# A change to a kernel

A Trainium2 kernel in raw Bass. Each change is traced through the code before it is run; then its result is given, and at the end why.

## The inputs

The reference program's inputs, by name, type and shape:

~~~text
r_dense_features: float32 [512, 128]
ids: int32 [512, 26]
tbl_0: float32 [1000, 128]
tbl_1: float32 [12500, 128]
tbl_2: float32 [1000, 128]
tbl_3: float32 [12500, 128]
tbl_4: float32 [1000, 128]
tbl_5: float32 [1250, 128]
tbl_6: float32 [12500, 128]
tbl_7: float32 [12500, 128]
tbl_8: float32 [125000, 128]
tbl_9: float32 [12500, 128]
tbl_10: float32 [12500, 128]
tbl_11: float32 [12500, 128]
tbl_12: float32 [1250, 128]
tbl_13: float32 [1000, 128]
tbl_14: float32 [1250, 128]
tbl_15: float32 [12500, 128]
tbl_16: float32 [1000, 128]
tbl_17: float32 [1000, 128]
tbl_18: float32 [12500, 128]
tbl_19: float32 [1250, 128]
tbl_20: float32 [1000, 128]
tbl_21: float32 [1000, 128]
tbl_22: float32 [1000, 128]
tbl_23: float32 [1000, 128]
tbl_24: float32 [1000, 128]
tbl_25: float32 [1000, 128]
W_top1: float32 [607, 512]
b_top1: float32 [512]
W_top2: float32 [512, 256]
b_top2: float32 [256]
W_top3: float32 [256, 1]
~~~

## The kernel

This version passes the check below. Lines that stand in the diff are not repeated here, as marked.

~~~python
from contextlib import ExitStack
import concourse.bass as bass
from concourse import mybir
B = 512
D = 128
VOCAB = [1000, 12500, 1000, 12500, 1000, 1250, 12500, 12500, 125000, 12500, 12500, 12500, 1250, 1000,
         1250, 12500, 1000, 1000, 12500, 1250, 1000, 1000, 1000, 1000, 1000, 1000]
NT = len(VOCAB)
F = NT + 1
P = 128
T = B // P
QS = 32
SLOTS = P // 4
# ... lines 14 to 43 stand in the diff
    ITEMS += [("hot", _i)] + AFTER_HOT[_i]
ITEMS += [("group", _t, _g) for _t in range(1, T) for _g in range(NG)]
BANKS, _turned = [], 0
# ... lines 47 to 61 stand in the diff
    return ITEMS.index(("hot", i)) + 1
def zs_done(t, c):
    if t < T - 1:
        return len(WHOLE) * (t + 1)
    return len(WHOLE) * t + PIECES_READ[c]
def pair_rows():
    rows = []
    for f in range(F):
        for k in range(1, SHIFTS + 1):
# ... lines 71 to 77 stand in the diff
    with ExitStack() as ctx:
        def sb(name, shape, dt=fp32):
            return ctx.enter_context(nc.sbuf_tensor(name, shape, dt))
        def pb(name, shape):
            return ctx.enter_context(nc.psum_tensor(name, shape, fp32))
        def sem(name):
# ... lines 84 to 134 stand in the diff
        s_lo = sem("s_lo")
        s_onehot = sem("s_onehot")
        s_tr = sem("s_tr")
        s_act = sem("s_act")
# ... lines 139 to 145 stand in the diff
        s_l1 = sem("s_l1")
# ... lines 147 to 195 stand in the diff
            kind, *which = ITEMS[n]
# ... lines 197 to 236 stand in the diff
                    copy_here(item)
# ... lines 238 to 303 stand in the diff
                if i:
# ... lines 305 to 322 stand in the diff
                    without_first(i, 1)
                    compare(i, range(HR))
                for h, half in enumerate(HALVES):
                    dve.wait_ge(s_mid, 2 * i + h + 1)
# ... lines 327 to 372 stand in the diff
            def bank_free(n):
                if BANKS[n] in BANKS[:n]:
                    last = max(m for m in range(n) if BANKS[m] == BANKS[n])
# ... lines 376 to 388 stand in the diff
                        if k % (HR // 2) == 0:
# ... lines 390 to 396 stand in the diff
                pe.wait_ge(s_dense, 16)
                for t in range(T):
                    last = nc.tensor.transpose(p_tr[0][:, t * P : (t + 1) * P], dense_rows[:, t, :], eye)
                last.then_inc(s_tr, 1)
# ... lines 401 to 420 stand in the diff
            pe.wait_ge(s_small, 16)
            for i in range(HOT):
                pick_hot(i)
                for kind, *which in AFTER_HOT[i]:
                    if kind == "dense":
# ... lines 426 to 515 stand in the diff
    from concourse.bass_utils import run_bass_kernel_spmd as run
    nc = bacc.Bacc("TRN2", target_bir_lowering=False, num_devices=1)
    arrays = {}
    def given(name, a):
        a = np.ascontiguousarray(a)
        arrays[name] = a
        return nc.dram_tensor(name, a.shape, mybir.dt.from_np(a.dtype), kind="ExternalInput").ap()
    w1 = np.asarray(inputs["W_top1"])
# ... lines 524 to 531 stand in the diff
        given("hot_ids", np.asarray(inputs["ids"])[:, HOT_TABLES].T),
# ... lines 533 to 540 stand in the diff
~~~

## The check

Each version is built for the chip and then run in the instruction-level simulator with its race detector on. The run must end, and the outputs must be finite and agree with the reference within bounds. A version can fail by a data race, a semaphore race, a deadlock, NaN or inf, wrong values, a read of memory that it has not written, or a refusal by the build. The simulator fills memory that was never written with NaN and refuses most reads of bytes that still belong to an earlier tile.

## Change 1, to the kernel above

~~~diff
--- before.py
+++ after.py
@@ -14,30 +14,33 @@
 H1, H2 = 512, 256
 N1, N2 = H1 // P, H2 // P
 WARM = 12
-HOT_FROM = [0, 0, 0, 0, 0, 0, 0, 3]
-HOT = len(HOT_FROM)
+HOT = 9
 HOT_ROWS = min(VOCAB)
 HR = 8
 HP = HOT_ROWS // HR
 HALVES = [slice(0, HR // 2), slice(HR // 2, HR)]
+HA = HP // 16 * 16
+RAWS = 3
+LANDED = 32
 HOT_TABLES = [i for i in range(NT) if VOCAB[i] == HOT_ROWS][:HOT]
 TABLES = HOT_TABLES + [i for i in range(NT) if i not in HOT_TABLES]
 FEATURES = [0] + [1 + i for i in TABLES]
-NG = 6
-FIRST_GATHERED = [sum(t >= start for start in HOT_FROM) for t in range(T)]
-STARTS = [[first, first + 4, first + 8, first + 12, first + 16, NT - 1, NT] for first in FIRST_GATHERED]
-GROUPS = [[range(starts[g], starts[g + 1]) for g in range(NG)] for starts in STARTS]
+GATHERED = NT - HOT
+GROUPS = [range(a, min(a + 4, NT)) for a in range(HOT, NT, 4)]
+NG = len(GROUPS)
 SHIFTS = (F - 1) // 2
 ZROWS = F + SHIFTS
 PAIRS = F * SHIFTS
 PC = 3
 KP = PAIRS // PC
 PF = F // PC
+GRAM_PARTS = 8
+PART = SLOTS // GRAM_PARTS
 WHOLE = [(0, F, 0), (F, ZROWS, 0)]
 SECOND_END = 2 * PF + SHIFTS
 PIECES = [(0, PF, 0), (PF + 1, F, PF + 1), (F, SECOND_END, 0), (SECOND_END, ZROWS, SECOND_END - F)]
 PIECES_READ = [1, 3, 4]
-TURNS = [1, 2, 3, 3, 4, 5]
+TURNS = [1, 2, 4, 5, 6, 7]
 AFTER_HOT = [[("dense",)] * (_i == 0) + [("group", 0, _g) for _g in range(NG) if TURNS[_g] == _i] for _i in range(HOT)]
 ITEMS = []
 for _i in range(HOT):
@@ -47,15 +50,12 @@
 for _item in ITEMS:
     BANKS.append(2 + _item[1] % 2 if _item[0] == "hot" else _turned % 2)
     _turned += _item[0] != "hot"
-FILL = [[(0,), (1,), (2, 3), (4,), (), (), (5,)]] + [[(), (0,), (1, 2), (3,), (), (), (4, 5)]] * (T - 3)
-FILL += [[(), (0,), (1, 2), (), (3,), (4, 5), ()], [()] * 7]
-BY_VECTOR = [(), (2, 3, 5)] + [(1, 2, 5)] * (T - 2)
-EYE, HOT_ROW, W3, B1, B2 = 0, P, P + HR, P + HR + N2, P + HR + N2 + N1
-PACKED = B2 + N2
+BY_VECTOR = [(), (1, 3), (1, 3), (1, 3)]
+FILL = [[(0, 1), (2, 3), (4,), ()], [(), (0, 1, 2), (3, 4), ()], [(), (0, 1), (2,), (3, 4)]]
+EYE, HOT_ROW, B1 = 0, P, P + HR
+PACKED = B1 + N1
 def by_vector(item):
     return item[0] == "group" and item[2] in BY_VECTOR[item[1]]
-def hot_columns(i):
-    return slice(HOT_FROM[i] * P, B)
 def copies(n, vector):
     return sum(by_vector(x) == vector for x in ITEMS[: n + 1])
 def hot_done(i):
@@ -71,7 +71,7 @@
             lo, hi = sorted((FEATURES[f], FEATURES[(f + k) % F]))
             rows.append(D + lo * F - lo * (lo + 1) // 2 + hi - lo - 1)
     return rows
-def build(nc, dense, ids, hot_ids, tables, w1, w2, packed, out):
+def build(nc, dense, ids, hot_ids, tables, w1, w2, b2, w3, packed, out, ids_half):
     fp32, bf16, fp16, i32 = mybir.dt.float32, mybir.dt.bfloat16, mybir.dt.float16, mybir.dt.int32
     ALU = mybir.AluOpType
     ACT = mybir.ActivationFunctionType
@@ -84,51 +84,60 @@
             return ctx.enter_context(nc.semaphore(name))
         idx = sb("idx", [P, T, NT], i32)
         dense_rows = sb("dense_rows", [P, T, D])
-        rows = sb("rows", [P, T, NT - FIRST_GATHERED[0], D])
+        rows = sb("rows", [P, T, GATHERED, D])
         xt = sb("xt", [D, T, P, F])
+        xd = sb("xd", [D, T, P])
         small = sb("small", [P, PACKED])
         eye = small[:, EYE : EYE + P]
         hot_row = small[0:HP, HOT_ROW : HOT_ROW + HR]
-        w3s = small[:, W3 : W3 + N2]
         b1s = small[:, B1 : B1 + N1]
-        b2s = small[:, B2 : B2 + N2]
-        ids32 = [sb(f"ids32{i}", [HP, B], i32) for i in range(2)]
-        idb = [sb(f"idb{i}", [HP, B], fp16) for i in range(2)]
-        raw = [sb(f"raw{i}", [HP, HR, D]) for i in range(2)]
+        ids32 = sb("ids32", [P, B], i32)
+        ids_rows = sb("ids_rows", [HOT, B], i32)
+        ids16 = sb("ids16", [HOT, B], fp16)
+        idb = sb("idb", [P, HOT, B], fp16)
+        raw = [sb(f"raw{i}", [HP, HR, D]) for i in range(RAWS)]
         rest = sb("rest", [HP, HR, D])
         parts = [sb(f"parts{i}", [HP, 3, HR, D], bf16) for i in range(2)]
         onehot = [sb(f"onehot{i}", [HP, HR, B], bf16) for i in range(2)]
         idle = sb("idle", [P, 512], bf16)
         zs = sb("zs", [P, ZROWS * QS])
-        flat = sb("flat", [P, PAIRS])
         pairs = sb("pairs", [KP, PC, P])
         w1s = sb("w1s", [P, 2 + PC, H1])
         w1d = sb("w1d", [P, H1])
         w2s = sb("w2s", [P, N1, H2])
+        ones = sb("ones", [1, P])
+        b2s = sb("b2s", [1, H2])
+        w3s = sb("w3s", [P, H2])
         h1 = sb("h1", [P, N1, P])
-        h2 = sb("h2", [P, N2, P])
-        y = sb("y", [1, B])
+        weighted = sb("weighted", [P, H2])
+        y = sb("y", [P, T])
         p_tr = [pb(f"p_tr{i}", [P, 512]) for i in range(2)]
         p_gram = pb("p_gram", [P, SLOTS * QS])
         p_pair = pb("p_pair", [P, 512])
         p_h1 = [pb(f"p_h1{i}", [P, 512]) for i in range(2)]
         p_h2 = pb("p_h2", [P, 512])
-        p_h2s = [p_h2[:, 0:P], p_pair[:, 3 * P : 4 * P]]
         p_items = p_tr + p_h1
         p_last_pairs = [p_pair, p_tr[0], p_tr[1]]
         s_ids = sem("s_ids")
-        s_hot_ids = [sem(f"s_hot_ids{i}") for i in range(2)]
+        s_first_ids = sem("s_first_ids")
+        s_ids_rows = sem("s_ids_rows")
+        s_ids16 = sem("s_ids16")
+        s_ids_half = sem("s_ids_half")
+        s_idb = [sem(f"s_idb{i}") for i in range(3)]
+        s_first_idb = sem("s_first_idb")
         s_dense = sem("s_dense")
         s_small = sem("s_small")
-        s_w1 = sem("s_w1")
+        s_w1d_in = sem("s_w1d_in")
+        s_w1p = sem("s_w1p")
         s_w2 = sem("s_w2")
-        s_raw = [sem(f"s_raw{i}") for i in range(2)]
+        s_w3 = sem("s_w3")
+        s_first_raw = [sem(f"s_first_raw{h}") for h in range(2)]
+        s_raw = [sem(f"s_raw{i}") for i in range(RAWS)]
         s_rows = [[sem(f"s_rows{t}_{g}") for g in range(NG)] for t in range(T)]
         s_idle = sem("s_idle")
+        s_ones = sem("s_ones")
         s_clear = sem("s_clear")
         s_w1d = sem("s_w1d")
-        s_idb0 = sem("s_idb0")
-        s_idb = sem("s_idb")
         s_hi = sem("s_hi")
         s_rest = sem("s_rest")
         s_mid = sem("s_mid")
@@ -139,7 +148,6 @@
         s_dve = sem("s_dve")
         s_gram = sem("s_gram")
         s_zs = sem("s_zs")
-        s_flat = sem("s_flat")
         s_pt = sem("s_pt")
         s_pairs = sem("s_pairs")
         s_pairs_dve = sem("s_pairs_dve")
@@ -147,49 +155,61 @@
         s_h1a = sem("s_h1a")
         s_h1b = sem("s_h1b")
         s_l2 = sem("s_l2")
-        s_h2a = sem("s_h2a")
-        s_h2b = sem("s_h2b")
-        s_l3 = sem("s_l3")
         s_y = sem("s_y")
         s_out = sem("s_out")
         block = ctx.enter_context(nc.Block())
+        def raw_landed(i):
+            return s_raw[i % RAWS], LANDED * (i // RAWS + (i % RAWS != 0))
         @block.sync
         def _(sp):
             def load_hot(i):
                 table = tables[HOT_TABLES[i]].rearrange("(p k) d -> p k d", k=HR)
-                sp.dma_start(raw[i % 2][:, :, :], table).then_inc(s_raw[i % 2], 16)
-            def load_ids(i):
-                sp.dma_start(ids32[i % 2][:, :], hot_ids[i : i + 1, :].to_broadcast([HP, B])).then_inc(s_hot_ids[i % 2], 16)
+                for part in (slice(0, HA), slice(HA, HP)):
+                    sp.dma_start(raw[i % RAWS][part, :, :], table[part, :, :]).then_inc(s_raw[i % RAWS], 16)
+            def spread_ids(a, b):
+                rows_of = bass.AP(ids_half.tensor, ids_half.offset + a * B, [[0, P], [B, b - a], [1, B]])
+                return sp.dma_start(idb[:, a:b, :], rows_of)
             sp.dma_start(idx[:, :, :], ids.rearrange("(t p) f -> p t f", p=P)).then_inc(s_ids, 16)
-            load_ids(0)
-            load_hot(0)
-            load_ids(1)
+            first = tables[HOT_TABLES[0]].rearrange("(p k) d -> p k d", k=HR)
+            for h, half in enumerate(HALVES):
+                for part in (slice(0, HA), slice(HA, HP)):
+                    sp.dma_start(raw[0][part, half, :], first[part, half, :]).then_inc(s_first_raw[h], 16)
+            sp.wait_ge(s_ids16, 1)
+            sp.dma_start(ids_half, ids16[:, :]).then_inc(s_ids_half, 16)
             load_hot(1)
+            sp.wait_ge(s_ids_half, 16)
+            spread_ids(1, 2).then_inc(s_idb[0], 16)
             sp.dma_start(dense_rows[:, :, :], dense.rearrange("(t p) d -> p t d", p=P)).then_inc(s_dense, 16)
-            for i in range(2, HOT):
-                if i == 2:
-                    sp.wait_ge(s_idb0, 1)
-                else:
-                    sp.wait_ge(s_idb, i - 2)
-                load_ids(i)
-                sp.wait_ge(s_hi, 2 * (i - 1))
-                sp.wait_ge(s_rest, 2 * (i - 1))
+            spread_ids(2, 4).then_inc(s_idb[1], 16)
+            load_hot(2)
+            spread_ids(4, HOT).then_inc(s_idb[2], 16)
+            w1_pairs = w1[2 * D :, :].rearrange("(c p) n -> p c n", p=KP)
+            w2_rows = w2.rearrange("(k p) n -> p k n", p=P)
+            for i in range(RAWS, HOT):
+                sp.wait_ge(s_hi, 2 * (i - RAWS + 1))
+                sp.wait_ge(s_rest, 2 * (i - RAWS + 1))
                 load_hot(i)
-                if i == 2:
-                    sp.dma_start(w1s[:, 0:2, :], w1[0 : 2 * D, :].rearrange("(k p) n -> p k n", p=D)).then_inc(s_w1, 16)
-                    sp.dma_start(w1s[0:KP, 2 : 2 + PC, :], w1[2 * D :, :].rearrange("(c p) n -> p c n", p=KP)).then_inc(s_w1, 16)
-                    sp.dma_start(w2s[:, :, :], w2.rearrange("(k p) n -> p k n", p=P)).then_inc(s_w2, 16)
+                if i == RAWS:
+                    sp.dma_start(w1s[:, 0:2, :], w1[0 : 2 * D, :].rearrange("(k p) n -> p k n", p=D)).then_inc(s_w1d_in, 16)
+                elif i <= RAWS + PC:
+                    c = i - RAWS - 1
+                    sp.dma_start(w1s[0:KP, 2 + c, :], w1_pairs[:, c, :]).then_inc(s_w1p, 16)
+                elif i == RAWS + PC + 1:
+                    sp.dma_start(w2s[:, :, :], w2_rows).then_inc(s_w2, 16)
+            columns = out.rearrange("(t p) o -> p (t o)", p=P)
+            sp.wait_ge(s_y, T - 1)
+            sp.dma_start(columns[:, 0 : T - 1], y[:, 0 : T - 1]).then_inc(s_out, 16)
             sp.wait_ge(s_y, T)
-            sp.dma_start(out.rearrange("b o -> o b"), y[:, :]).then_inc(s_out, 16)
-            sp.wait_ge(s_out, 16)
+            sp.dma_start(columns[:, T - 1 : T], y[:, T - 1 : T]).then_inc(s_out, 16)
+            sp.wait_ge(s_out, 32)
         @block.gpsimd
         def _(pool):
             pool.wait_ge(s_ids, 16)
             for t in range(T):
                 for g in range(NG):
-                    for j in GROUPS[t][g]:
+                    for j in GROUPS[g]:
                         pool.indirect_dma_start(
-                            rows[:, t, j - FIRST_GATHERED[0], :], None, tables[TABLES[j]],
+                            rows[:, t, j - HOT, :], None, tables[TABLES[j]],
                             bass.IndirectOffsetOnAxis(ap=idx[:, t, j : j + 1], axis=0),
                         ).then_inc(s_rows[t][g], 16)
         def copy_out(copy, n):
@@ -197,40 +217,43 @@
             bank = p_items[BANKS[n]]
             if kind == "group":
                 t, g = which
-                size, f = len(GROUPS[t][g]), 1 + GROUPS[t][g][0]
+                size, f = len(GROUPS[g]), 1 + GROUPS[g][0]
                 dst = xt[:, t, :, f : f + size].rearrange("d b f -> d f b")
                 return copy(dst, bank[:, 0 : size * P].rearrange("d (f b) -> d f b", f=size))
-            f, t0 = (1 + which[0], HOT_FROM[which[0]]) if which else (0, 0)
-            return copy(xt[:, t0:, :, f], bank[:, t0 * P :].rearrange("d (t b) -> d t b", b=P))
+            f = 1 + which[0] if which else 0
+            return copy(xt[:, :, :, f], bank[:, :].rearrange("d (t b) -> d t b", b=P))
         @block.scalar
         def _(act):
+            act.dma_start(ids_rows[:, :], hot_ids).then_inc(s_ids_rows, 16)
+            act.dma_start(ids32[:, :], hot_ids[0:1, :].to_broadcast([P, B])).then_inc(s_first_ids, 16)
             act.dma_start(small[:, :], packed).then_inc(s_small, 16)
             def copy_here(item):
                 n = ITEMS.index(item)
                 if not by_vector(item):
                     act.wait_ge(s_tr, n + 1)
+                    if item == ("dense",):
+                        nc.scalar.copy(xd[:, :, :], p_items[BANKS[n]][:, :].rearrange("d (t b) -> d t b", b=P))
                     copy_out(nc.scalar.copy, n).then_inc(s_act, 1)
-            def ids_out(i):
-                act.wait_ge(s_hot_ids[i % 2], 16 * (i // 2 + 1))
-                if i >= 2:
-                    act.wait_ge(s_onehot, HR * (i - 1))
-                nc.scalar.copy(idb[i % 2][:, hot_columns(i)], ids32[i % 2][:, hot_columns(i)]).then_inc(s_idb, 1)
             def first_part(i):
-                act.wait_ge(s_raw[i % 2], 16 * (i // 2 + 1))
+                if i:
+                    act.wait_ge(*raw_landed(i))
                 if i >= 2:
                     act.wait_ge(s_tr, hot_done(i - 2))
-                for half in HALVES:
-                    nc.scalar.copy(parts[i % 2][:, 0, half, :], raw[i % 2][:, half, :]).then_inc(s_hi, 1)
+                for h, half in enumerate(HALVES):
+                    if i == 0:
+                        act.wait_ge(s_first_raw[h], LANDED)
+                    nc.scalar.copy(parts[i % 2][:, 0, half, :], raw[i % RAWS][:, half, :]).then_inc(s_hi, 1)
             def second_part(i):
                 for h, half in enumerate(HALVES):
                     act.wait_ge(s_rest, 2 * i + h + 1)
                     nc.scalar.copy(parts[i % 2][:, 1, half, :], rest[:, half, :]).then_inc(s_mid, 1)
             first_part(0)
+            act.dma_start(w3s[:, :], w3.to_broadcast([P, H2])).then_inc(s_w3, 16)
+            act.dma_start(b2s[:, :], b2).then_inc(s_w3, 16)
             second_part(0)
             for i in range(HOT):
                 if i + 1 < HOT:
                     first_part(i + 1)
-                    ids_out(i + 1)
                     second_part(i + 1)
                 copy_here(("hot", i))
                 for item in AFTER_HOT[i]:
@@ -238,66 +261,48 @@
             act.wait_ge(s_small, 16)
             for t in range(T):
                 def fill(step):
-                    for g in FILL[t][step]:
-                        copy_here(("group", t + 1, g))
-                def pick(c, end):
-                    z = zs[:, :]
-                    shift = 1 if t == T - 1 and c == 0 else QS
-                    z = bass.AP(z.tensor, z.offset + shift + c * PF * (QS + 1), [z.ap[0], [QS + 1, (end - c) * PF], [shift, SHIFTS]])
-                    act.wait_ge(s_zs, zs_done(t, end - 1))
-                    if t:
-                        act.wait_ge(s_pt, t)
-                    once = flat[:, c * KP : end * KP].rearrange("p (f k) -> p f k", k=SHIFTS)
-                    nc.scalar.copy(once, z).then_inc(s_flat, 1)
+                    if t < T - 1:
+                        for g in FILL[t][step]:
+                            copy_here(("group", t + 1, g))
                 fill(0)
                 fill(1)
+                if t:
+                    act.wait_ge(s_l1, N1 * t)
                 if t < T - 1:
-                    pick(0, PC)
-                    fill(2)
                     act.wait_ge(s_pt, t + 1)
-                    if t:
-                        act.wait_ge(s_l1, 2 * t)
                     for a, b in ((0, 1), (1, PC)):
                         turned = p_pair[0:KP, a * P : b * P].rearrange("p (c b) -> p c b", b=P)
                         nc.scalar.copy(pairs[:, a:b, :], turned).then_inc(s_pairs, 1)
                 else:
-                    def pairs_out(c):
+                    for c in (0, 2):
                         act.wait_ge(s_pt, t + c + 1)
                         nc.scalar.copy(pairs[:, c, :], p_last_pairs[c][0:KP, 0:P]).then_inc(s_pairs, 1)
-                    act.wait_ge(s_l1, 2 * t)
-                    pick(0, 1)
-                    pairs_out(0)
-                    pick(1, 2)
-                    pick(2, 3)
-                    pairs_out(2)
-                fill(3)
-                act.wait_ge(s_l1, 2 * t + 1)
-                if t:
-                    act.wait_ge(s_l2, 2 * t)
+                fill(2)
                 for n in range(N1 // 2):
+                    act.wait_ge(s_l1, N1 * t + n + 1)
+                    if t:
+                        act.wait_ge(s_l2, t)
                     nc.scalar.activation(h1[:, n, :], p_h1[0][:, n * P : (n + 1) * P], ACT.Relu,
                                          bias=b1s[:, n : n + 1]).then_inc(s_h1a, 1)
-                fill(4)
-                fill(5)
-                act.wait_ge(s_l2, 2 * t + 1)
-                if t:
-                    act.wait_ge(s_l3, t)
-                nc.scalar.activation(h2[:, 0, :], p_h2s[0], ACT.Relu, bias=b2s[:, 0:1]).then_inc(s_h2a, 1)
-                fill(6)
+                fill(3)
         @block.vector
         def _(dve):
             nc.vector.memset(idle[:, :], 0.0).then_inc(s_idle, 1)
+            nc.vector.memset(ones[:, :], 1.0).then_inc(s_ones, 1)
+            dve.wait_ge(s_ids_rows, 16)
+            nc.vector.tensor_copy(ids16[:, :], ids_rows[:, :]).then_inc(s_ids16, 1)
+            dve.wait_ge(s_first_ids, 16)
+            nc.vector.tensor_copy(idb[0:HP, 0, :], ids32[0:HP, :]).then_inc(s_first_idb, 1)
             dve.wait_ge(s_small, 16)
             def compare(i, ks):
-                if i:
-                    dve.wait_ge(s_idb, i)
-                else:
-                    dve.wait_ge(s_idb0, 1)
+                if i == 0:
+                    dve.wait_ge(s_first_idb, 1)
+                else:
+                    dve.wait_ge(s_idb[(i > 1) + (i > 3)], 16)
                 if i >= 2:
                     dve.wait_ge(s_tr, hot_done(i - 2))
-                cols = hot_columns(i)
                 for k in ks:
-                    nc.vector.tensor_scalar(onehot[i % 2][:, k, cols], idb[i % 2][:, cols], hot_row[:, k : k + 1], None,
+                    nc.vector.tensor_scalar(onehot[i % 2][:, k, :], idb[0:HP, i, :], hot_row[:, k : k + 1], None,
                                             ALU.is_equal).then_inc(s_onehot, 1)
             def without_first(i, h):
                 dve.wait_ge(s_hi, 2 * i + h + 1)
@@ -305,18 +310,17 @@
                     dve.wait_ge(s_mid, 2 * i)
                     dve.wait_ge(s_lo, 2 * i)
                 half = HALVES[h]
-                nc.vector.tensor_sub(rest[:, half, :], raw[i % 2][:, half, :], parts[i % 2][:, 0, half, :]).then_inc(s_rest, 1)
-            dve.wait_ge(s_hot_ids[0], 16)
-            nc.vector.tensor_copy(idb[0][:, :], ids32[0][:, :]).then_inc(s_idb0, 1)
+                nc.vector.tensor_sub(rest[:, half, :], raw[i % RAWS][:, half, :], parts[i % 2][:, 0, half, :]).then_inc(s_rest, 1)
             for i in range(HOT):
                 if i == HOT // 2:
                     nc.vector.memset(p_gram[:, :], 0.0).then_inc(s_clear, 1)
-                    dve.wait_ge(s_w1, 32)
+                if i == HOT - 2:
+                    dve.wait_ge(s_w1d_in, 16)
                     nc.vector.tensor_add(w1d[:, :], w1s[:, 0, :], w1s[:, 1, :]).then_inc(s_w1d, 1)
                 if i == 0:
-                    compare(i, range(HR - 2))
+                    compare(i, range(HR // 2))
                     without_first(i, 0)
-                    compare(i, range(HR - 2, HR))
+                    compare(i, range(HR // 2, HR))
                     without_first(i, 1)
                 else:
                     without_first(i, 0)
@@ -327,46 +331,45 @@
                     dve.wait_ge(s_rest, 2 * i + h + 1)
                     nc.vector.tensor_sub(parts[i % 2][:, 2, half, :], rest[:, half, :], parts[i % 2][:, 1, half, :]).then_inc(s_lo, 1)
             def results_out(t):
-                row = y[:, t * P : (t + 1) * P].rearrange("o (s q) -> o q s", q=4)
-                dve.wait_ge(s_l3, t + 1)
-                nc.vector.tensor_copy(row, p_h2[0:1, N2 * P : (N2 + 1) * P].rearrange("o (q s) -> o q s", q=4)).then_inc(s_y, 1)
+                dve.wait_ge(s_l2, t + 1)
+                nc.vector.scalar_tensor_tensor(weighted[:, :], p_h2[:, 0:H2], 0.0, w3s[:, :], ALU.max, ALU.mult,
+                                               accum_out=y[:, t : t + 1]).then_inc(s_y, 1)
             for t in range(T):
                 def fill(step):
-                    for g in FILL[t][step]:
-                        item = ("group", t + 1, g)
-                        n = ITEMS.index(item)
-                        if by_vector(item):
-                            dve.wait_ge(s_tr, n + 1)
-                            copy_out(nc.vector.tensor_copy, n).then_inc(s_dve, 1)
+                    if t < T - 1:
+                        for g in FILL[t][step]:
+                            item = ("group", t + 1, g)
+                            n = ITEMS.index(item)
+                            if by_vector(item):
+                                dve.wait_ge(s_tr, n + 1)
+                                copy_out(nc.vector.tensor_copy, n).then_inc(s_dve, 1)
                 z = zs[:, :].rearrange("p (g f) -> p g f", f=QS)
                 gram = p_gram[:, :].rearrange("p (s g) -> p g s", g=QS)
+                fill(0)
+                if t == T - 1:
+                    results_out(t - 1)
                 dve.wait_ge(s_gram, t + 1)
                 if t:
-                    dve.wait_ge(s_flat, t)
+                    dve.wait_ge(s_pt, t)
                 for a, b, g in WHOLE if t < T - 1 else PIECES:
                     nc.vector.transpose(z[:, a:b, :], gram[:, g : g + b - a, :]).then_inc(s_zs, 1)
-                if t == T - 1:
+                if t == 0:
+                    dve.wait_ge(s_w3, 32)
+                elif t < T - 1:
+                    results_out(t - 1)
+                else:
                     dve.wait_ge(s_pt, t + 2)
-                    dve.wait_ge(s_l1, 2 * t)
+                    dve.wait_ge(s_l1, N1 * t)
                     nc.vector.tensor_copy(pairs[:, 1, :], p_last_pairs[1][0:KP, 0:P]).then_inc(s_pairs_dve, 1)
-                    results_out(t - 1)
-                for step in (0, 1, 2, 3):
-                    fill(step)
-                dve.wait_ge(s_l1, 2 * t + 2)
-                if t:
-                    dve.wait_ge(s_l2, 2 * t)
+                fill(1)
+                fill(2)
                 for n in range(N1 // 2, N1):
+                    dve.wait_ge(s_l1, N1 * t + n + 1)
+                    if t:
+                        dve.wait_ge(s_l2, t)
                     nc.vector.tensor_scalar(h1[:, n, :], p_h1[1][:, (n - 2) * P : (n - 1) * P], b1s[:, n : n + 1], 0.0,
                                             ALU.add, ALU.max).then_inc(s_h1b, 1)
-                fill(4)
-                fill(5)
-                dve.wait_ge(s_l2, 2 * t + 2)
-                if t:
-                    dve.wait_ge(s_l3, t)
-                nc.vector.tensor_scalar(h2[:, 1, :], p_h2s[1], b2s[:, 1:2], 0.0, ALU.add, ALU.max).then_inc(s_h2b, 1)
-                fill(6)
-                if t < T - 2:
-                    results_out(t)
+                fill(3)
             results_out(T - 1)
         @block.tensor
         def _(pe):
@@ -376,13 +379,12 @@
                     vector = by_vector(ITEMS[last])
                     pe.wait_ge(s_dve if vector else s_act, copies(last, vector))
             def features_copied(t):
-                n = max(ITEMS.index(("group", t, NG - 1)), *(ITEMS.index(("hot", i)) for i in range(HOT) if HOT_FROM[i] <= t))
+                n = max(ITEMS.index(("group", t, NG - 1)), ITEMS.index(("hot", HOT - 1)))
                 pe.wait_ge(s_act, copies(n, False))
                 if copies(n, True):
                     pe.wait_ge(s_dve, copies(n, True))
             def pick_hot(i):
                 n = ITEMS.index(("hot", i))
-                cols = hot_columns(i)
                 bank_free(n)
                 for j, made in enumerate((s_hi, s_mid, s_lo)):
                     for k in range(HR):
@@ -390,7 +392,7 @@
                             pe.wait_ge(made, 2 * i + 1 + k // (HR // 2))
                         if j == 0:
                             pe.wait_ge(s_onehot, HR * i + k + 1)
-                        last = nc.tensor.matmul(p_items[BANKS[n]][:, cols], parts[i % 2][:, j, k, :], onehot[i % 2][:, k, cols],
+                        last = nc.tensor.matmul(p_items[BANKS[n]][:, :], parts[i % 2][:, j, k, :], onehot[i % 2][:, k, :],
                                                 start=j == k == 0, stop=j == 2 and k == HR - 1)
                 last.then_inc(s_tr, 1)
             def turn_dense():
@@ -401,20 +403,59 @@
             def turn_group(t, g):
                 n = ITEMS.index(("group", t, g))
                 bank_free(n)
-                pe.wait_ge(s_rows[t][g], 16 * len(GROUPS[t][g]))
-                for m, j in enumerate(GROUPS[t][g]):
-                    last = nc.tensor.transpose(p_items[BANKS[n]][:, m * P : (m + 1) * P], rows[:, t, j - FIRST_GATHERED[0], :], eye)
+                pe.wait_ge(s_rows[t][g], 16 * len(GROUPS[g]))
+                for m, j in enumerate(GROUPS[g]):
+                    last = nc.tensor.transpose(p_items[BANKS[n]][:, m * P : (m + 1) * P], rows[:, t, j - HOT, :], eye)
                 last.then_inc(s_tr, 1)
-            def layer1(t, k, outputs=range(N1)):
-                for n in outputs:
-                    if k == 0:
-                        w, x = w1d[:, n * P : (n + 1) * P], xt[:, t, :, 0].rearrange("d (s q) -> d q s", q=4)
+            def gram(t, part):
+                if part == 0:
+                    features_copied(t)
+                    if t:
+                        pe.wait_ge(s_zs, zs_done(t - 1, PC - 1))
                     else:
-                        w, x = w1s[0:KP, 1 + k, n * P : (n + 1) * P], pairs[:, k - 1, :]
-                    last = nc.tensor.matmul(p_h1[n // 2][:, n % 2 * P : (n % 2 + 1) * P], w, x, start=k == 0 and n % 2 == 0, stop=k == PC,
-                                            skip_group_check=True)
-                    if k == PC and n % 2:
-                        last.then_inc(s_l1, 1)
+                        pe.wait_ge(s_clear, 1)
+                for s in range(part * PART, (part + 1) * PART):
+                    for q in range(4):
+                        x = xt[:, t, q * SLOTS + s, :]
+                        last = nc.tensor.matmul(p_gram[q * QS : q * QS + F, s * QS : s * QS + F], x, x, start=True, stop=True)
+                if part == GRAM_PARTS - 1:
+                    last.then_inc(s_gram, 1)
+            def layer1_dense(t):
+                if t:
+                    pe.wait_ge(s_h1a, 2 * t)
+                    pe.wait_ge(s_h1b, 2 * t)
+                else:
+                    pe.wait_ge(s_w1d, 1)
+                for n in range(N1):
+                    nc.tensor.matmul(p_h1[n // 2][:, n % 2 * P : (n % 2 + 1) * P], w1d[:, n * P : (n + 1) * P], xd[:, t, :],
+                                     start=n % 2 == 0, stop=False, skip_group_check=True)
+            def turn_pairs(t, c, bank):
+                z = zs[:, :]
+                shift = 1 if t == T - 1 and c == 0 else QS
+                z = bass.AP(z.tensor, z.offset + shift + c * PF * (QS + 1), [z.ap[0], [QS + 1, PF], [shift, SHIFTS]])
+                pe.wait_ge(s_zs, zs_done(t, c))
+                return nc.tensor.transpose(bank, z, eye)
+            def layer1(n, c):
+                last = nc.tensor.matmul(p_h1[n // 2][:, n % 2 * P : (n % 2 + 1) * P], w1s[0:KP, 2 + c, n * P : (n + 1) * P],
+                                        pairs[:, c, :], start=False, stop=c == PC - 1, skip_group_check=True)
+                if c == PC - 1:
+                    last.then_inc(s_l1, 1)
+            def layer2_bias(t):
+                if t == 0:
+                    pe.wait_ge(s_w2, 16)
+                    pe.wait_ge(s_w3, 32)
+                    pe.wait_ge(s_ones, 1)
+                else:
+                    pe.wait_ge(s_y, t)
+                nc.tensor.matmul(p_h2[:, 0:H2], ones[:, :], b2s[:, :], start=True, stop=False)
+            def layer2(t, k):
+                if k < N1 // 2:
+                    pe.wait_ge(s_h1a, 2 * t + k + 1)
+                else:
+                    pe.wait_ge(s_h1b, 2 * t + k - 1)
+                last = nc.tensor.matmul(p_h2[:, 0:H2], h1[:, k, :], w2s[:, k, :], start=False, stop=k == N1 - 1)
+                if k == N1 - 1:
+                    last.then_inc(s_l2, 1)
             pe.wait_ge(s_idle, 1)
             for _ in range(WARM):
                 nc.tensor.matmul(p_h1[0][:, :], idle[:, 0:P], idle[:, :], start=True, stop=True)
@@ -426,90 +467,85 @@
                         turn_dense()
                     else:
                         turn_group(*which)
-            def turn_pairs(c, bank):
-                return nc.tensor.transpose(bank[0:KP, :], flat[:, c * KP : (c + 1) * KP], eye)
-            def layer3(t):
-                for k, made in enumerate((s_h2a, s_h2b)):
-                    pe.wait_ge(made, t + 1)
-                    last = nc.tensor.matmul(p_h2[0:1, N2 * P : (N2 + 1) * P], w3s[:, k : k + 1], h2[:, k, :],
-                                            start=k == 0, stop=k == N2 - 1)
-                last.then_inc(s_l3, 1)
             for t in range(T):
                 def fill(step):
-                    for g in FILL[t][step]:
-                        turn_group(t + 1, g)
-                fill(0)
-                features_copied(t)
-                if t:
-                    pe.wait_ge(s_zs, zs_done(t - 1, PC - 1))
-                else:
-                    pe.wait_ge(s_clear, 1)
-                for s in range(SLOTS):
-                    for q in range(4):
-                        x = xt[:, t, 4 * s + q, :]
-                        last = nc.tensor.matmul(p_gram[q * QS : q * QS + F, s * QS : s * QS + F], x, x, start=True, stop=True)
-                last.then_inc(s_gram, 1)
-                if t:
-                    pe.wait_ge(s_h1a, 2 * t)
-                    pe.wait_ge(s_h1b, 2 * t)
-                else:
-                    pe.wait_ge(s_w1d, 1)
-                    pe.wait_ge(s_act, copies(ITEMS.index(("hot", HOT - 1)), False))
-                fill(1)
-                layer1(t, 0)
-                fill(2)
-                if t:
+                    if t < T - 1:
+                        for g in FILL[t][step]:
+                            turn_group(t + 1, g)
+                if t == 0:
+                    for part in range(GRAM_PARTS):
+                        gram(0, part)
+                        if part == GRAM_PARTS // 4:
+                            fill(0)
+                    layer1_dense(0)
+                    fill(1)
+                else:
+                    if t == T - 1:
+                        layer2(t - 1, 2)
+                        layer2(t - 1, 3)
+                        for part in range(GRAM_PARTS // 2):
+                            gram(t, part)
+                        layer1_dense(t)
+                        for part in range(GRAM_PARTS // 2, GRAM_PARTS):
+                            gram(t, part)
+                        layer2_bias(t)
+                    else:
+                        layer2(t - 1, 2)
+                        layer2(t - 1, 3)
+                        layer1_dense(t)
+                        fill(1)
+                if t < T - 1:
+                    if t:
+                        pe.wait_ge(s_pairs, 2 * t)
+                    for c in range(PC):
+                        last = turn_pairs(t, c, p_pair[0:KP, c * P : (c + 1) * P])
+                    last.then_inc(s_pt, 1)
+                    fill(2)
+                    ahead = t + 1 < T - 1
+                    if t == 0:
+                        pe.wait_ge(s_w1p, 16 * PC)
+                    pe.wait_ge(s_pairs, 2 * t + 1)
+                    for n in range(N1):
+                        layer1(n, 0)
+                        if ahead and n == 1:
+                            gram(t + 1, 0)
+                    pe.wait_ge(s_pairs, 2 * t + 2)
+                    for n in range(N1):
+                        if ahead:
+                            gram(t + 1, n + 1)
+                        for c in range(1, PC):
+                            layer1(n, c)
+                    fill(3)
+                    if ahead:
+                        gram(t + 1, 5)
+                    layer2_bias(t)
+                    layer2(t, 0)
+                    if ahead:
+                        gram(t + 1, 6)
+                    layer2(t, 1)
+                    if ahead:
+                        gram(t + 1, 7)
+                else:
                     pe.wait_ge(s_pairs, 2 * t)
-                pe.wait_ge(s_flat, t + 1)
-                if t < T - 1:
-                    for c in range(PC):
-                        last = turn_pairs(c, p_pair[:, c * P : (c + 1) * P])
-                    last.then_inc(s_pt, 1)
-                    fill(3)
+                    turn_pairs(t, 0, p_last_pairs[0][0:KP, 0:P]).then_inc(s_pt, 1)
                     pe.wait_ge(s_pairs, 2 * t + 1)
-                    layer1(t, 1)
+                    layer1(0, 0)
+                    turn_pairs(t, 1, p_last_pairs[1][0:KP, 0:P]).then_inc(s_pt, 1)
+                    layer1(1, 0)
+                    turn_pairs(t, 2, p_last_pairs[2][0:KP, 0:P]).then_inc(s_pt, 1)
+                    layer1(2, 0)
+                    layer1(3, 0)
+                    pe.wait_ge(s_pairs_dve, 1)
+                    for n in range(N1):
+                        layer1(n, 1)
                     pe.wait_ge(s_pairs, 2 * t + 2)
-                else:
-                    turn_pairs(0, p_last_pairs[0][:, 0:P]).then_inc(s_pt, 1)
-                    layer3(t - 1)
-                    pe.wait_ge(s_pairs, 2 * t + 1)
-                    layer1(t, 1, [0])
-                    pe.wait_ge(s_flat, t + 2)
-                    turn_pairs(1, p_last_pairs[1][:, 0:P]).then_inc(s_pt, 1)
-                    layer1(t, 1, [1])
-                    pe.wait_ge(s_flat, t + 3)
-                    turn_pairs(2, p_last_pairs[2][:, 0:P]).then_inc(s_pt, 1)
-                    layer1(t, 1, range(2, N1))
-                for n in range(N1):
-                    for c in range(1, PC):
-                        if t == T - 1 and n == 0:
-                            if c == 1:
-                                pe.wait_ge(s_pairs_dve, 1)
-                            else:
-                                pe.wait_ge(s_pairs, 2 * t + c)
-                        layer1(t, 1 + c, [n])
-                fill(4)
-                if t == 0:
-                    pe.wait_ge(s_w2, 16)
-                else:
-                    pe.wait_ge(s_y, t)
-                def layer2(k, n):
-                    return nc.tensor.matmul(p_h2s[n], w2s[:, k, n * P : (n + 1) * P], h1[:, k, :], start=k == 0, stop=k == N1 - 1)
-                for k in range(N1 // 2):
-                    pe.wait_ge(s_h1a, 2 * t + k + 1)
-                    for n in range(N2):
-                        layer2(k, n)
-                fill(5)
-                for n in range(N2):
-                    for k in range(N1 // 2, N1):
-                        if n == 0:
-                            pe.wait_ge(s_h1b, 2 * t + k - 1)
-                        last = layer2(k, n)
-                    last.then_inc(s_l2, 1)
-                fill(6)
-                if t < T - 2:
-                    layer3(t)
-            layer3(T - 1)
+                    layer1(0, 2)
+                    layer1(1, 2)
+                    layer1(2, 2)
+                    layer2(t, 0)
+                    layer1(3, 2)
+                    for k in range(1, N1):
+                        layer2(t, k)
 def kernel(**inputs):
     import numpy as np
     import concourse.bacc as bacc
@@ -524,8 +560,7 @@
     order = list(range(D)) + list(range(w1.shape[0] - D, w1.shape[0])) + pair_rows()
     rows = np.zeros((P, HR), np.float32)
     rows[:HP] = np.arange(HOT_ROWS).reshape(HP, HR)
-    by_tile = [np.asarray(inputs[x]).reshape(-1, P).T for x in ("W_top3", "b_top1", "b_top2")]
-    packed = np.concatenate([np.eye(P, dtype=np.float32), rows] + by_tile, axis=1)
+    packed = np.concatenate([np.eye(P, dtype=np.float32), rows, np.asarray(inputs["b_top1"]).reshape(N1, P).T], axis=1)
     args = [
         given("dense", inputs["r_dense_features"]),
         given("ids_", np.asarray(inputs["ids"])[:, TABLES]),
@@ -533,8 +568,11 @@
         [given(f"table{i}", inputs[f"tbl_{i}"]) for i in range(NT)],
         given("w1", w1[order]),
         given("w2", inputs["W_top2"]),
+        given("b2", np.asarray(inputs["b_top2"]).reshape(1, H2)),
+        given("w3", np.asarray(inputs["W_top3"]).reshape(1, H2)),
         given("packed", packed),
         nc.dram_tensor("out", (B, 1), mybir.dt.float32, kind="ExternalOutput").ap(),
+        nc.dram_tensor("ids_half", (HOT, B), mybir.dt.float16).ap(),
     ]
     build(nc, *args)
     return run(nc, [arrays], core_ids=[0]).results[0]["out"]
~~~

### Trace

1. Hunks in order.
   - Constants: `HOT = 9`, three raw slots, `GROUPS` over 17 gathered tables, `NG = 5`, new `TURNS`, `FILL` and `BY_VECTOR`.
   - Buffers and semaphores: `xd`, `ids_rows`, `ids16`, a nine-row `idb`, `ones`, `b2s`, a broadcast `w3s`, `weighted` and `y [P, T]`. `flat` and `h2` go.
   - SP: split raw loads, the id route through DRAM `ids_half`, split weight loads, two output stores.
   - ACT: five id and constant loads, the `xd` copy, no `pick`, and Relu waits of `N1 * t + n + 1`.
   - DVE: id casts, `compare` on `idb[0:HP, i, :]`, and layer 3 as `scalar_tensor_tensor`.
   - PE: gram in eight parts, `turn_pairs` straight from `zs`, `layer1` incrementing `s_l1` for each n, and layer 2 with a bias matmul into `p_h2`.
   - Host: arguments `b2`, `w3`, `ids_half`.

2. Constants. Twelve tables have 1000 rows, so nine hot ones exist. `GROUPS` is 9-12, 13-16, 17-20, 21-24 and 25. `TURNS` has six entries but only five are indexed: 1, 2, 4, 5, 6, all below 9. Each `FILL` row names groups 0 to 4 once. The hot items alternate banks 2 and 3, ending with hot 8 in bank 2.

3. Space. Large buffers per partition: rows 34816, xt 55296, idb 9216, raw 12288, parts 12288, onehot 16384, w1s 10240 bytes. The full list comes to about 184300 bytes, well below the roughly 208 KiB that the Trainium skill's SBUF page calls usable. PSUM is 2+2+1+2+1 = 8 banks.

4. Are raw slots counted correctly? `raw_landed` gives 32 for i=1, 32 for i=2, 32 for i=3 (slot 0 used `s_first_raw` before), 64 for i=4 and 96 for i=8. Each load makes two increments of 16. Load 3 waits for `s_hi` and `s_rest` of 2, which is table 0 finished; load 8 waits for 12, table 5 finished. The counts and the slot reuse agree.

5. Who writes `idb` before `compare`? Row 0 comes from DVE under `s_first_idb`. Row 1 is under `s_idb[0]`, rows 2-3 under `s_idb[1]`, rows 4-8 under `s_idb[2]`, and `(i > 1) + (i > 3)` selects exactly those. `ids_half` is stored after `s_ids16` and read after `s_ids_half` reaches 16. Ids below 1000 are exact in fp16.

6. Is batch order still consistent? Gram slot (q, s) is now batch `q * SLOTS + s`, and the 32x32 transpose puts it on partition 32q+s. That is natural order, matching `xd[:, t, :]` and `y[:, t]`. The last tile skips z row 9. Chunk 0 there uses shift 1 in rows 0-8, and chunk 1 starts reading at row 10, so row 9 is not needed.

7. Is `xd` complete before PE reads it? ACT writes it before the dense `copy_out`, whose increment PE waits for in `features_copied(0)`. The ACT queue is strict FIFO. `layer1_dense(0)` follows that wait, which also covers hot 7 and hot 8 in the two `p_h1` banks.

8. Can the pipeline deadlock? In t=0, group (1,4) is turned in `fill(2)` and ACT copies it in `fill(2)` before any Relu wait, so `gram(1, 0)` can proceed. In t=1, DVE waits for `s_l2` of 1, which PE supplies from `layer2(0, 3)` at the start of t=1. In t=2, PE's `fill(3)` needs groups 1 and 2 copied, done in steps 1 and 2. At t=3, `layer2_bias(3)` needs `s_y` of 3, and `results_out(2)` needs only `layer2(2, 3)`, issued earlier. No cycle appears.

9. Buffer reuse: `zs` is rewritten after `s_pt >= t`; `pairs` after `s_l1 >= 4t`; `h1` after `s_l2 >= t`; `p_h2` after `s_y >= t`. `p_gram` for t+1 waits for all transposes of t. The last pair transposes use three different banks, with counts 4, 5 and 6 matched by their readers.

10. New operands. The bias is K=1: `ones [1, 128]` by `b2s [1, 256]` gives [128, 256]. The layer-3 instruction has one PSUM tensor input, which is allowed. `turn_pairs` hands PE a [128, 9, 13] view; the element count 117 matches the output rows. Whether the builder accepts that rank is not settled by printed lines.

11. Layer 1 accumulation: `start=n % 2 == 0` clears the bank's bits at n=0, n=1 overwrites its clear columns, and later chunks accumulate. The arithmetic is sound.

12. Does any engine read a `p_h1` bank while PE still writes it? The old code incremented only `if k == PC and n % 2`, after both column blocks of the bank. The new `if c == PC - 1: last.then_inc(s_l1, 1)` fires for every n. ACT waits `act.wait_ge(s_l1, N1 * t + n + 1)` and reads `p_h1[0][:, n * P : (n + 1) * P]`.
    - t=2 has `ahead` false. PE issues (0,1), (0,2), then (1,1), (1,2). `layer1(0, 2)` raises `s_l1` to 9, so ACT may read columns 0-127 of `p_h1[0]`. PE meanwhile writes columns 128-255 of the same bank, on all partitions.
    - t=0 puts `gram(1, 2)` between them, which adds time but no wait on ACT.
    - t=3 runs `layer1(0, 2)` then `layer1(1, 2)`, again with no wait between.

13. Could another wait close it? ACT's `s_l2 >= t` is met already at the start of t=2. PE's next wait on `s_h1a` comes in `layer2(t, 0)`, after the t=2 writes. `p_h1[0]` is one 2 KiB bank, so disjoint columns do not separate the accesses. The Trainium skill's PSUM page says two engines on one bank and quadrant collide even at different addresses, and asks for guarding by bank. DVE has the same exposure: it reads n=2 from `p_h1[1]` at `s_l1` of 4t+3 while PE writes n=3 there.

14. Weighing. The counts, reuse waits and batch order hold. The rank of the pair-transpose operand is a small build risk. The unguarded sharing of `p_h1[0]` between ACT reads and PE writes occurs in every tile and is met first at t=0; it should be reported as a PSUM bank conflict.

Verdict before the run: it fails with a data race (chance of passing: 23 in 100).

### Result

The version was refused by the build.

~~~text
ValueError: Your last dimension for out ap.ap=[[1, 128], [128, 3]] isn't contiguous! This results in O(n) DMAs for 1 element each. Fix or silence with `dma_start(..., allow_slow_non_contiguous=True)` or `with nc.allow_non_contiguous_dma(reason=...)`, which add [1, 1] padding
  line 577, in kernel: build(nc, *args)
  line 163, in build: @block.sync
  line 201, in _: sp.dma_start(columns[:, 0 : T - 1], y[:, 0 : T - 1]).then_inc(s_out, 16)
~~~

## Trying a fix

No step of the trace found this; step 6 settles only the batch order of `y[:, t]`. The message refuses the first output store on its out side: in `[[1, 128], [128, 3]]` the pairs are [step, count]. `out` is (B, 1), so `out.rearrange("(t p) o -> p (t o)", p=P)` steps 1 over p and P = 128 over t, and the slice `0 : T - 1` keeps 3 columns. The last dimension thus jumps 128 elements. The new `columns` view set this off; the old store ran 512 results along one row. A repair has to store tile by tile: `out[t * P : (t + 1) * P, :]` is 128 adjacent results with a unit last step, and matches `y[:, t : t + 1]`. The final store takes its slice from the same strided view, so it is mended too. Four stores make the final count `16 * T`. Turning `y` on PE would also do, but needs more buffers and waits.

~~~diff
--- before.py
+++ after.py
@@ -197,10 +197,8 @@
                 elif i == RAWS + PC + 1:
                     sp.dma_start(w2s[:, :, :], w2_rows).then_inc(s_w2, 16)
-            columns = out.rearrange("(t p) o -> p (t o)", p=P)
-            sp.wait_ge(s_y, T - 1)
-            sp.dma_start(columns[:, 0 : T - 1], y[:, 0 : T - 1]).then_inc(s_out, 16)
-            sp.wait_ge(s_y, T)
-            sp.dma_start(columns[:, T - 1 : T], y[:, T - 1 : T]).then_inc(s_out, 16)
-            sp.wait_ge(s_out, 32)
+            for t in range(T):
+                sp.wait_ge(s_y, t + 1)
+                sp.dma_start(out[t * P : (t + 1) * P, :], y[:, t : t + 1]).then_inc(s_out, 16)
+            sp.wait_ge(s_out, 16 * T)
         @block.gpsimd
         def _(pool):
~~~

Each store now has a last dimension of step 1 and count 1 on both sides. `s_y` reaches t + 1 once column t is written, later columns are other bytes, and the only wait on `s_out` takes the full 64. Hidden faults remain possible, since the build stopped in the SP block: the rank of the `turn_pairs` operand, the `scalar_tensor_tensor` call, and the shared `p_h1` bank of step 12. These keep the chance moderate. Chance of passing: 62 in 100.

The patched version was refused by the build.

~~~text
AssertionError: matmul: the stationary operand (lhsT) lowers to [[1280, 128], [33, 9], [32, 13]], which must be a [K, M] pattern with exactly one free dimension (got 3 dims including the partition dim); slice or rearrange lhsT so its free dims merge (the compiler back end: "RHS AP can only have one free dimension")
  line 575, in kernel: build(nc, *args)
  line 372, in build: @block.tensor
  line 499, in _: last = turn_pairs(t, c, p_pair[0:KP, c * P : (c + 1) * P])
  line 435, in turn_pairs: return nc.tensor.transpose(bank, z, eye)
~~~

### A second try, on top of the first

The first fault is gone, and one that it hid now shows: the build passed the SP, ACT and DVE blocks and stopped in PE. `transpose` passes `z` as the stationary operand, which must have one free dimension. `turn_pairs` gives it steps `QS + 1` = 33 over 9 features and `QS` = 32 over 13 shifts; merging needs 33 = 32 * 13. Removing `flat` set this off; with shift 1 in the last tile, steps 33 and 1 do not merge either. A repair must supply a dense [P, KP] chunk, so ACT's `pick` into `flat` returns: once per tile, three times in the last, so PE waits for `t + 1`, then 4, 5 and 6. The other printed stationary operands have one free dimension. The bank overlap of step 12 is closed too: readers of `p_h1` wait for both columns of their bank.

~~~diff
--- before.py
+++ after.py
@@ -102,4 +102,5 @@
         idle = sb("idle", [P, 512], bf16)
         zs = sb("zs", [P, ZROWS * QS])
+        flat = sb("flat", [P, PAIRS])
         pairs = sb("pairs", [KP, PC, P])
         w1s = sb("w1s", [P, 2 + PC, H1])
@@ -149,4 +150,5 @@
         s_gram = sem("s_gram")
         s_zs = sem("s_zs")
+        s_flat = sem("s_flat")
         s_pt = sem("s_pt")
         s_pairs = sem("s_pairs")
@@ -265,7 +267,17 @@
                 fill(0)
                 fill(1)
+                def pick(c, end):
+                    z = zs[:, :]
+                    shift = 1 if t == T - 1 and c == 0 else QS
+                    z = bass.AP(z.tensor, z.offset + shift + c * PF * (QS + 1), [z.ap[0], [QS + 1, (end - c) * PF], [shift, SHIFTS]])
+                    act.wait_ge(s_zs, zs_done(t, end - 1))
+                    if t:
+                        act.wait_ge(s_pt, t)
+                    once = flat[:, c * KP : end * KP].rearrange("p (f k) -> p f k", k=SHIFTS)
+                    nc.scalar.copy(once, z).then_inc(s_flat, 1)
                 if t:
                     act.wait_ge(s_l1, N1 * t)
                 if t < T - 1:
+                    pick(0, PC)
                     act.wait_ge(s_pt, t + 1)
                     for a, b in ((0, 1), (1, PC)):
@@ -273,10 +285,12 @@
                         nc.scalar.copy(pairs[:, a:b, :], turned).then_inc(s_pairs, 1)
                 else:
-                    for c in (0, 2):
-                        act.wait_ge(s_pt, t + c + 1)
-                        nc.scalar.copy(pairs[:, c, :], p_last_pairs[c][0:KP, 0:P]).then_inc(s_pairs, 1)
+                    for c in range(PC):
+                        pick(c, c + 1)
+                        if c != 1:
+                            act.wait_ge(s_pt, t + c + 1)
+                            nc.scalar.copy(pairs[:, c, :], p_last_pairs[c][0:KP, 0:P]).then_inc(s_pairs, 1)
                 fill(2)
                 for n in range(N1 // 2):
-                    act.wait_ge(s_l1, N1 * t + n + 1)
+                    act.wait_ge(s_l1, N1 * t + N1 // 2)
                     if t:
                         act.wait_ge(s_l2, t)
@@ -363,5 +377,5 @@
                 fill(2)
                 for n in range(N1 // 2, N1):
-                    dve.wait_ge(s_l1, N1 * t + n + 1)
+                    dve.wait_ge(s_l1, N1 * t + N1)
                     if t:
                         dve.wait_ge(s_l2, t)
@@ -429,9 +443,6 @@
                                      start=n % 2 == 0, stop=False, skip_group_check=True)
             def turn_pairs(t, c, bank):
-                z = zs[:, :]
-                shift = 1 if t == T - 1 and c == 0 else QS
-                z = bass.AP(z.tensor, z.offset + shift + c * PF * (QS + 1), [z.ap[0], [QS + 1, PF], [shift, SHIFTS]])
-                pe.wait_ge(s_zs, zs_done(t, c))
-                return nc.tensor.transpose(bank, z, eye)
+                pe.wait_ge(s_flat, t + 1 + (c if t == T - 1 else 0))
+                return nc.tensor.transpose(bank, flat[:, c * KP : (c + 1) * KP], eye)
             def layer1(n, c):
                 last = nc.tensor.matmul(p_h1[n // 2][:, n % 2 * P : (n % 2 + 1) * P], w1s[0:KP, 2 + c, n * P : (n + 1) * P],
~~~

`flat[:, c * KP : (c + 1) * KP]` is one free run of 117, the form that the passing version turned. DVE rewrites `zs` after `s_pt`, which follows PE's wait on `s_flat` and so ACT's read; `pick` rewrites `flat` after the same count. No wait of `pick` depends on a later ACT step, so no cycle is seen. The 1404 bytes fit. The rest of the PE block is still unbuilt, and values and races are unrun, which holds the chance down. Chance of passing: 72 in 100.

The patched version passed the check.

The pass confirms that the store loop and the dense `flat` operand build and run; it was not run on a chip. Together they end both refusals, but the direct transpose from `zs` and the single three-column store are given up. The store loop only quiets the builder's check, since the stores still move 512 single elements. The first try wrongly says that a repair has to store tile by tile: the message itself names two ways to allow the strided store. Nor must the stationary operand be dense, as the second try has it: the message asks only for one free dimension. The two changed `s_l1` waits add order within each `p_h1` bank; no run tested them alone, so step 12's fault stays unproven for this check.

## Why change 1 failed

Two rules decide this case, and both are the builder's, as its messages state them. In raw Bass, a DMA pattern whose last dimension is not contiguous is refused unless it is explicitly allowed; the Trainium skill's DMA page gives the cost, one descriptor per element for a strided last dimension. Outside DoubleRow, the stationary operand of a matmul, and so the input of `transpose`, must have exactly one free dimension once its free dims merge.

Before the change, the store used `out.rearrange("b o -> o b")`, whose last dimension is 512 adjacent elements. ACT's `pick` wrote the strided view of `zs` densely into `flat`, and the pair transposes on PE read only slices of `flat`.

The store loop makes no run longer: four stores of 128 single elements are 512, the same as 384 plus 128. Whether the second store, `columns[:, T - 1 : T]`, would also have been refused is not run.

On a chip. The build refuses this version, so no program exists and nothing reaches a chip.

The trace in hindsight. Step 1 named "two output stores" and no later step worked out their DRAM side. Step 6 took up `y[:, t]` only as batch order.

Step 10 raised the right question about the pair transpose, but checked only the element count, 117, and left the rank as "a small build risk" in step 14. The second run settles it: the build refuses that operand. The removal of `flat`, listed in step 1, was the clue, since the kernel before the change copied the pairs there first.

Step 12's overlap is supported by the printed lines and the PSUM page. No run reached it with the waits of change 1: two ended at the build, and the patched version had changed them. The kernel before the change raised `s_l1` only under `and n % 2`, with waits of `2 * t + 1` and `2 * t + 2`. Step 14 ranked this run-time fault first, although a refusal by the build comes before any run.

To carry over. When a change rearranges a DRAM tensor for a DMA, write out the step and count of each dimension after slicing. In raw Bass, a last dimension with count above 1 and a step above 1 is refused by this builder unless it is explicitly allowed. Do the same for every stationary operand on PE, the input of a transpose included: outside DoubleRow, its free dimensions must merge into one.
